# Interleaving the token-mixing tiles with the xn transposes across TensorE, ScalarE and VectorE in the first layernorm phase

A Trainium2 kernel in raw Bass, reviewed for correctness before it was run.

## The reference

~~~python
import numpy as np
import jax
import jax.numpy as jnp
def _softmax(x, axis=-1):
    return jax.nn.softmax(x, axis=axis)
def _gelu(x):
    return jax.nn.gelu(x, approximate=True)
def _silu(x):
    return jax.nn.silu(x)
def _sigmoid(x):
    return jax.nn.sigmoid(x)
def _layernorm(x, axis=-1, eps=1e-05):
    m = jnp.mean(x, axis=axis, keepdims=True)
    v = jnp.var(x, axis=axis, keepdims=True)
    return (x - m) / jnp.sqrt(v + eps)
def _scatter_add(tgt, idx, src, axis=0):
    return tgt.at[idx].add(src)
def _segment_sum(src, seg, n):
    return jax.ops.segment_sum(src, seg, n)
kernel_name = 'mk_early_fusion_d1_tok_img1024_r4_d3165b'
def setup_inputs(seed: int=0):
    np.random.seed(seed)
    _w = jnp.asarray
    def _rec_inputs():
        import jax
        import jax.numpy as jnp
        _rk = jax.random.key(seed)
        x = -0.000125008 + 0.999885 * jax.random.normal(jax.random.fold_in(_rk, 1), (8, 512, 256, 4), jnp.float32)
        txt = -8.03667e-05 + 0.656214 * jax.random.normal(jax.random.fold_in(_rk, 2), (8, 128, 256), jnp.float32)
        return (x, txt)
    x, txt = _rec_inputs()
    def _L0_tok_setup():
        import jax, jax.numpy as jnp
        import numpy as np
        key = jax.random.key(seed)
        k1, k2, k3 = jax.random.split(key, 3)
        B, H, I, O, Dp1 = (4, 512, 256, 256, 4)
        x = jax.random.normal(k1, (B, H, I, Dp1), dtype=jnp.float32)
        weight = 0.1 * jax.random.normal(k2, (O, Dp1), dtype=jnp.float32)
        weighted_sum = 0.1 * jax.random.normal(k3, (O, I), dtype=jnp.float32)
        return {'x': x, 'weight': weight, 'weighted_sum': weighted_sum}
    _L0_tok_all = _L0_tok_setup()
    _L0_tok_in = {k: v for k, v in _L0_tok_all.items() if k in ('weight', 'weighted_sum')}
    del _L0_tok_all
    def _L0_attn_setup():
        import jax, jax.numpy as jnp
        import numpy as np
        B, T, D = (4, 512, 256)
        H, Dh = (16, 64)
        key = jax.random.key(seed)
        ks = jax.random.split(key, 5)
        std_qkv = float(np.sqrt(2.0 / (Dh * D)))
        std_o = float(np.sqrt(2.0 / (D * Dh)))
        return {'x': jax.random.normal(ks[0], (B, T, D), dtype=jnp.float32), 'W_Q': jax.random.normal(ks[1], (H, Dh, D), dtype=jnp.float32) * std_qkv, 'b_Q': jnp.zeros((H, Dh), dtype=jnp.float32), 'W_K': jax.random.normal(ks[2], (H, Dh, D), dtype=jnp.float32) * std_qkv, 'b_K': jnp.zeros((H, Dh), dtype=jnp.float32), 'W_V': jax.random.normal(ks[3], (H, Dh, D), dtype=jnp.float32) * std_qkv, 'b_V': jnp.zeros((H, Dh), dtype=jnp.float32), 'W_O': jax.random.normal(ks[4], (H, D, Dh), dtype=jnp.float32) * std_o, 'b_O': jnp.zeros((D,), dtype=jnp.float32)}
    _L0_attn_all = _L0_attn_setup()
    _L0_attn_in = {k: v for k, v in _L0_attn_all.items() if k in ('W_Q', 'b_Q', 'W_K', 'b_K', 'W_V', 'b_V', 'W_O', 'b_O')}
    del _L0_attn_all
    def _L0_ffn_setup():
        import jax, jax.numpy as jnp
        import numpy as np
        BLOCK = 32
        W_BITS = 4
        ACT_BITS = 16
        def act_qdq(x):
            qmax = 2.0 ** (ACT_BITS - 1) - 1.0
            scale = jnp.maximum(jnp.max(jnp.abs(x)) / qmax, 1e-12)
            return jnp.clip(jnp.round(x / scale), -qmax - 1.0, qmax) * scale
        def fixed_qdq_u16(x):
            scale = 1.0 / 65536.0
            return jnp.clip(jnp.round(x / scale), 0.0, 65535.0) * scale
        def lpbq_dequant(w):
            O, I = w.shape
            qmax = 2.0 ** (W_BITS - 1) - 1.0
            wb = w.reshape(O, I // BLOCK, BLOCK)
            s = jnp.maximum(jnp.max(jnp.abs(wb), axis=-1, keepdims=True) / qmax, 1e-12)
            wq = jnp.clip(jnp.round(wb / s), -qmax - 1.0, qmax) * s
            return wq.reshape(O, I)
        key = jax.random.key(seed)
        k1, k2, k3, k4 = jax.random.split(key, 4)
        B, S, H, I = (2, 1024, 256, 768)
        x = jax.random.normal(k1, (B, S, H), jnp.float32)
        w_gate = jax.random.normal(k2, (I, H), jnp.float32) * 0.02
        w_up = jax.random.normal(k3, (I, H), jnp.float32) * 0.02
        w_down = jax.random.normal(k4, (H, I), jnp.float32) * 0.02
        return {'x': x, 'w_gate': w_gate, 'w_up': w_up, 'w_down': w_down}
    _L0_ffn_all = _L0_ffn_setup()
    _L0_ffn_in = {k: v for k, v in _L0_ffn_all.items() if k in ('w_gate', 'w_up', 'w_down')}
    del _L0_ffn_all
    return {'x': x, 'txt': txt, 'L0_tok_weight': _L0_tok_in['weight'], 'L0_tok_weighted_sum': _L0_tok_in['weighted_sum'], 'L0_attn_W_Q': _L0_attn_in['W_Q'], 'L0_attn_b_Q': _L0_attn_in['b_Q'], 'L0_attn_W_K': _L0_attn_in['W_K'], 'L0_attn_b_K': _L0_attn_in['b_K'], 'L0_attn_W_V': _L0_attn_in['W_V'], 'L0_attn_b_V': _L0_attn_in['b_V'], 'L0_attn_W_O': _L0_attn_in['W_O'], 'L0_attn_b_O': _L0_attn_in['b_O'], 'L0_ffn_w_gate': _L0_ffn_in['w_gate'], 'L0_ffn_w_up': _L0_ffn_in['w_up'], 'L0_ffn_w_down': _L0_ffn_in['w_down']}
def reference(x, txt, L0_tok_weight, L0_tok_weighted_sum, L0_attn_W_Q, L0_attn_b_Q, L0_attn_W_K, L0_attn_b_K, L0_attn_W_V, L0_attn_b_V, L0_attn_W_O, L0_attn_b_O, L0_ffn_w_gate, L0_ffn_w_up, L0_ffn_w_down):
    import jax
    import jax.numpy as jnp
    def _L0_tok_ref(x, weight, weighted_sum):
        import jax, jax.numpy as jnp
        import numpy as np
        return jnp.einsum('bhid,oi,od->bho', x, weighted_sum, weight)
    def _L0_attn_ref(x, W_Q, b_Q, W_K, b_K, W_V, b_V, W_O, b_O):
        import jax, jax.numpy as jnp
        import numpy as np
        B, T, D = (4, 512, 256)
        H, Dh = (16, 64)
        Q = jnp.einsum('btd,hkd->bthk', x, W_Q) + b_Q
        K = jnp.einsum('btd,hkd->bthk', x, W_K) + b_K
        V = jnp.einsum('btd,hkd->bthk', x, W_V) + b_V
        d_head = W_Q.shape[1]
        scores = jnp.einsum('bqhk,bshk->bhqs', Q, K) / jnp.sqrt(jnp.asarray(d_head, x.dtype))
        attn = jax.nn.softmax(scores, axis=-1)
        out_h = jnp.einsum('bhqs,bshk->bqhk', attn, V)
        return jnp.einsum('bqhk,hdk->bqd', out_h, W_O) + b_O
    def _L0_ffn_ref(x, w_gate, w_up, w_down):
        import jax, jax.numpy as jnp
        import numpy as np
        BLOCK = 32
        W_BITS = 4
        ACT_BITS = 16
        def act_qdq(x):
            qmax = 2.0 ** (ACT_BITS - 1) - 1.0
            scale = jnp.maximum(jnp.max(jnp.abs(x)) / qmax, 1e-12)
            return jnp.clip(jnp.round(x / scale), -qmax - 1.0, qmax) * scale
        def fixed_qdq_u16(x):
            scale = 1.0 / 65536.0
            return jnp.clip(jnp.round(x / scale), 0.0, 65535.0) * scale
        def lpbq_dequant(w):
            O, I = w.shape
            qmax = 2.0 ** (W_BITS - 1) - 1.0
            wb = w.reshape(O, I // BLOCK, BLOCK)
            s = jnp.maximum(jnp.max(jnp.abs(wb), axis=-1, keepdims=True) / qmax, 1e-12)
            wq = jnp.clip(jnp.round(wb / s), -qmax - 1.0, qmax) * s
            return wq.reshape(O, I)
        x = act_qdq(x)
        up = act_qdq(x @ lpbq_dequant(w_up).T)
        gate = act_qdq(x @ lpbq_dequant(w_gate).T)
        sig = fixed_qdq_u16(jax.nn.sigmoid(gate))
        gate = act_qdq(gate * sig)
        o = act_qdq(gate * up)
        return o @ lpbq_dequant(w_down).T
    h = _L0_tok_ref(x, L0_tok_weight, L0_tok_weighted_sum)
    h = jnp.concatenate([h, txt], axis=1)
    h = h + _L0_attn_ref(_layernorm(h, axis=-1), L0_attn_W_Q, L0_attn_b_Q, L0_attn_W_K, L0_attn_b_K, L0_attn_W_V, L0_attn_b_V, L0_attn_W_O, L0_attn_b_O)
    h = h + _L0_ffn_ref(_layernorm(h, axis=-1), L0_ffn_w_gate, L0_ffn_w_up, L0_ffn_w_down)
    return h
_drawn_inputs = setup_inputs
def setup_inputs(seed=0):
    import zlib
    import numpy as np
    out = dict(_drawn_inputs(seed))
    spreads = {'L0_attn_b_Q': (0.0, 0.8),
     'L0_attn_b_K': (0.0, 0.8),
     'L0_attn_b_V': (0.0, 0.1),
     'L0_attn_b_O': (0.0, 0.1)}
    factors = {'L0_attn_W_Q': 8.0, 'L0_attn_W_K': 8.0, 'L0_attn_W_V': 8.0}
    for name, (base, spread) in spreads.items():
        noise = np.random.default_rng([zlib.crc32(name.encode()), seed]).standard_normal(out[name].shape)
        drawn = base * np.exp(spread * noise) if base else spread * noise
        out[name] = jnp.asarray(drawn.astype(out[name].dtype))
    for name, factor in factors.items():
        out[name] = (out[name] * factor).astype(out[name].dtype)
    return out
~~~

## The kernel before

This version passed the check below.

Parts that the change does not touch are left out, as marked.

~~~python
import concourse.bass as bass
from concourse import mybir
from contextlib import ExitStack
F32, F16, I16, U16 = mybir.dt.float32, mybir.dt.float16, mybir.dt.int16, mybir.dt.uint16
I32, U32 = mybir.dt.int32, mybir.dt.uint32
ALU = mybir.AluOpType
ACT = mybir.ActivationFunctionType
AX = mybir.AxisListType
RMAX = bass.bass_isa.ReduceOp.max
B = 8
T_IMG, T_TXT = 512, 128
T = T_IMG + T_TXT
TT = T // 128
HT = T // 2
D = 256
KT = D // 128
DC = 4
HEADS, DH = 16, 64
HD = HEADS * DH
PAIRS = HEADS // 2
F = 768
FT = F // 128
BLK = 32
NBLK = FT * D // BLK
LN_EPS = 1e-5
QMAX16, QMAX4 = 32767.0, 7.0
W_SCALE = 8.0
M_UNIT = 32768.0
RING = 4
LEAD = 4
UNITS = B * FT
GC = 1024
NG = FT * B * T // GC
DT = 4
ND = B * TT // DT
class Ready:
    def __init__(self, eng, sem, base=0):
        self.eng, self.sem, self.base, self.n = eng, sem, base, 0
    def __call__(self, ins, wait=True):
        self.n += 1
        ins.then_inc(self.sem, 1)
        if wait:
            self.eng.wait_ge(self.sem, self.base + self.n)
def build(nc, xT, txt, ws, wb, wq, wk, wv, wo, bq, bk, bv, bo, w_up, w_gate, w_down, out):
    ctx = ExitStack()
    with ctx:
        sem = lambda name: ctx.enter_context(nc.semaphore(name))
        start = 16512
        end = 229344
        at = [start]
        def place(name, shape, dt, where=None):
            where = at if where is None else where
            n = mybir.dt.size(dt)
            for k in shape[1:]:
# ... lines 55 to 88 left out
        XB = 2 * KT * T
        x_at = at[0]
        X = place("X", [128, B * XB], F16)
# ... lines 92 to 131 left out
        G = place("G", [128, FT, B * T], F32, a)
# ... lines 133 to 151 left out
        ps = ctx.enter_context(nc.psum_tensor("ps", [128, 8, 512], F32))
# ... lines 153 to 156 left out
        h_dram = nc.dram_tensor("h_scratch", [B, TT, 128, D], F32, kind="Internal").ap()
        u_dram = nc.dram_tensor("u_scratch", [128, FT * B * T], F32, kind="Internal").ap()
        S_SCORE, S_OUT, S_X, S_XI, S_U, S_UM, S_G, S_GM, S_T, S_TM, S_O, S_OM, S_Y, S_TMP, S_RED, S_ALL = (
# ... lines 160 to 170 left out
        vec_chain = sem("vec_chain")
        norm_chain = sem("norm_chain")
        work_full = [sem("work0_full"), sem("work1_full")]
        work_free = [sem("work0_free"), sem("work1_free")]
# ... lines 175 to 200 left out
        START = [("Q", 0, 0), ("K", 0, 1)] + [("max", k, (1 + k) % 2) for k in range(10)] + [("row", 0, 1), ("Q", 1, 0)]
        TAIL = [("inv", 0, 1), ("sum", 0, 0), ("inv", 1, 0), ("O", 0, 1), ("O", 1, 0), ("O", 2, 1), ("O", 3, 0), ("O", 4, 1),
                ("L", 0, 0), ("L", 1, 1), ("L", 2, 0), ("L", 3, 1), ("L", 4, 0)]
        def counted(order, x, upto=None):
            n = 0
            for name, k, y in order:
# ... lines 207 to 210 left out
        def finishing(s):
            return min(s, 2) if isinstance(s, int) else 2
        def slot_base(x, b, s, last=False):
            per_slot = 8 if x == 0 else 7
            short = (3 if x == 0 else 0)
# ... lines 216 to 218 left out
            return counted(START, x) + per_batch * b + before - skipped
        def n_work(b, s, use, i=0, last=False):
            x0, x1 = slot_base(0, b, s, last), slot_base(1, b, s, last)
            if use == "sum":
# ... lines 223 to 238 left out
        TAIL_AFTER_SUM = counted(TAIL, 0) - counted(TAIL, 0, ("sum", 0))
        def slots(body, b, last):
            eng = body.eng
            body(b, 0, 0, False)
            body(b, 1, 1, False)
            with eng.Fori(0, 2) as g:
                body(b, 2 + 2 * g, 0, False)
                body(b, 3 + 2 * g, 1, False)
            body(b, 6, 0, last)
            body(b, 7, 1, last)
# ... lines 249 to 291 left out
        def _(pool):
# ... lines 293 to 311 left out
            def pool_slot(b, s, par, last):
                S = 8 * b + s
# ... lines 314 to 331 left out
            with pool.Fori(0, B - 1) as b:
                slots(pool_slot, b, False)
            slots(pool_slot, B - 1, True)
            def all_max(k):
# ... lines 336 to 350 left out
        def _(pe):
            mm = nc.tensor.matmul
            def tok(b, i):
                pe.wait_ge(x_loaded[i], 16 * (b + 1))
                pe.wait_ge(h_copied, 4 * b + i + 1)
                for n in range(KT * DC):
                    k, d = divmod(n, DC)
                    last = mm(ps[:, i, 0:D], xbuf[i][:, k, d, :], w2[:, k, d, :], start=n == 0, stop=n == KT * DC - 1)
                last.then_inc(tok_done, 1)
            def xn_transposes(b):
                for i in range(TT):
                    pe.wait_ge(xn_ready, TT * b + i + 1)
                    pe.wait_ge(x_lo_ready, TT * b + (1 if i == 4 else 0))
                    for k in range(KT):
                        last = nc.tensor.transpose(ps[:, 4 + i % 4, k * 128:(k + 1) * 128], xn[:, i, k * 128:(k + 1) * 128], ident[:, :])
                    last.then_inc(xt_done, 1)
            pe.wait_ge(w2_ready, KT)
            with pe.Fori(0, LEAD - 1) as b:
                for i in range(4):
                    tok(b, i)
            pe.wait_ge(ident_ready, 2)
            for w in range(3):
                pe.wait_ge(ffn_deq, w + 1)
                for g in range(2):
                    n = 2 * w + g
                    bank = 4 + 2 * (n % 2)
                    if n >= 2:
                        pe.wait_ge(ffn_lo_ready, 2 * (n - 1))
                    for m in range(6):
                        if w < 2:
                            src = ffn_raw[w][:, m * D + g * 128:m * D + (g + 1) * 128]
                            dst = ps[:, bank + m // 3, (m % 3) * 128:(m % 3 + 1) * 128]
                        else:
                            dt_, f = divmod(m, 3)
                            src = ffn_raw[w][:, dt_ * F + (3 * g + f) * 128:dt_ * F + (3 * g + f + 1) * 128]
                            dst = ps[:, bank + dt_, f * 128:(f + 1) * 128]
                        last = nc.tensor.transpose(dst, src, ident[:, :])
                    last.then_inc(ffn_t_done, 1)
            for i in range(4):
                tok(LEAD - 1, i)
            pe.wait_ge(ffn_lo_ready, 12)
            with pe.Fori(0, B - LEAD) as c:
                for i in range(4):
                    tok(c + LEAD, i)
                for k in range(2):
                    xn_transposes(2 * c + k)
            def use(where, fill):
                x, n = where
                pe.wait_ge(work_free[x], n - 1)
                fill(work[x]).then_inc(work_full[x], 1)
            def project(wi, bb, pair):
                def fill(w):
                    n = 0
                    for k in range(KT):
                        for wt, xs in ((w_hi[wi], (0, 1)), (w_lo[wi], (0,))):
                            lhsT = wt[:, k, bass.ds(pair * 128, 128)]
                            for xp in xs:
                                for half in range(2):
                                    last = mm(w[:, half, 0:HT], lhsT, X[:, bass.ds(bb * XB + (xp * KT + k) * T + half * HT, HT)],
                                              start=n < 2, stop=n >= 10)
                                    n += 1
                    return last
                return fill
            def project_v(bb, j):
                if j > 1:
                    pe.wait_ge(v_copied, TT * bb + j - 1)
                n = 0
                for k in range(KT):
                    for xp, wt in ((0, w_hi[2]), (0, w_lo[2]), (1, w_hi[2])):
                        lhsT = X[:, bass.ds(bb * XB + (xp * KT + k) * T + j * 128, 128)]
                        for c in range(2):
                            last = mm(v_bank[j % 2][:, c, :], lhsT, wt[:, k, c * 512:(c + 1) * 512], start=n < 2, stop=n >= 10)
                            n += 1
                last.then_inc(v_projected, 1)
            def max_tile(par, i):
                def fill(w):
                    t, h = divmod(i, 2)
                    for half in range(2):
                        last = mm(w[:, half, 0:HT], qA[par][:, h, t * 128:(t + 1) * 128], kA[par][:, h, half * HT:(half + 1) * HT],
                                  start=True, stop=True)
                    return last
                return fill
            def max_row(w):
                flat = w.rearrange("p a n -> p (a n)")
                for h in range(2):
                    for t in range(TT):
                        last = mm(flat[64 + 32 * h:65 + 32 * h, t * 128:(t + 1) * 128], nmax16[:, 2 * t + h:2 * t + h + 1], ident16[:, :],
                                  start=True, stop=True)
# ... lines 439 to 475 left out
            def pe_slot(b, s, par, last):
                S = 8 * b + s
# ... lines 478 to 488 left out
                for u in range(10):
                    half, j = divmod(u, TT)
                    for h in range(2):
                        pe.wait_ge(prob_ready, n_prob(*back(S, u, 1), h))
                        mm(score[h], kA[par][:, h, j * 128:(j + 1) * 128], qA[par][:, h, half * HT:(half + 1) * HT], start=True, stop=False)
                        mm(score[h], kB[par][0:65, h, j * 128:(j + 1) * 128], qB[par][0:65, h, half * HT:(half + 1) * HT],
                           start=False, stop=True).then_inc(score_ready, 1)
                    if u == 0 and nxt:
                        use(n_work(b, s, "K", last=last), project(1, b + (s + 1) // 8, (s + 1) % 8))
# ... lines 498 to 558 left out
            with pe.Fori(0, B - 1) as b:
                slots(pe_slot, b, False)
                pe_tail(b, False)
            slots(pe_slot, B - 1, True)
            pe_tail(B - 1, True)
# ... lines 564 to 570 left out
                        pe.wait_ge(xl_ready, b + 1)
                    for f in range(FT):
                        pe.wait_ge(unit_copied, (1 - w) * UNITS + FT * b + f + 1)
                        banks = ps[:, 2 * (f % 3):2 * (f % 3) + 2, :]
                        m = 0
                        for k in range(KT):
                            for wt, xs in ((ffn_hi[w], (0, 1)), (ffn_lo[w], (0,))):
                                for xp in xs:
                                    for half in range(2):
                                        last = mm(banks[:, half, 0:HT], wt[:, k * F + f * 128:k * F + (f + 1) * 128],
                                                  X[:, bass.ds(b * XB + (xp * KT + k) * T + half * HT, HT)], start=m < 2, stop=m >= 10)
                                        m += 1
                        last.then_inc(unit_done, 1)
            pe.wait_ge(unit_copied, 3 + 2 * UNITS)
            with pe.Fori(0, ND // 2) as c:
                for k in range(2):
                    n = 2 * c + k
                    pe.wait_ge(ol_ready, n + 1)
                    for j in range(DT):
                        pe.wait_ge(y_ready, DT * n)
                        m = 0
                        for f in range(FT):
                            for ot, wt in ((oh, ffn_hi[2]), (oh, ffn_lo[2]), (ol, ffn_hi[2])):
                                last = mm(ps[:, 4 * k + j, 0:D], ot[k][:, f, j * 128:(j + 1) * 128], wt[:, f * D:(f + 1) * D],
                                          start=m == 0, stop=m == 3 * FT - 1)
                                m += 1
                        last.then_inc(y_done, 1)
        @block.scalar
        def _(act):
            fn = nc.scalar.activation
            for i, w in enumerate((wq, wk, wv)):
                act.dma_start(w_raw[i][:, :].rearrange("p (k n) -> p k n", k=KT), w.rearrange("(k p) n -> p k n", p=128)).then_inc(attn_w_loaded, 16)
            act.dma_start(w_raw[3][:, :].rearrange("p (k n) -> p k n", k=PAIRS), wo.rearrange("(k p) n -> p k n", p=128)).then_inc(wo_loaded, 16)
            for i, bias in enumerate((bq, bk, bv)):
                act.dma_start(b_raw[:, i, :], bias).then_inc(bias_loaded, 16)
                if i < 2:
                    act.dma_start(b_second[:, i, :], bias[64:128, :]).then_inc(bias_loaded, 16)
            act.dma_start(bo_row[:, :], bo.unsqueeze(0).to_broadcast([128, D])).then_inc(bias_loaded, 16)
            for i, w in enumerate((w_up, w_gate, w_down)):
                act.dma_start(ffn_raw[i][:, :].rearrange("p (k n) -> p k n", k=(FT, FT, KT)[i]), w.rearrange("(k p) n -> p k n", p=128)).then_inc(ffn_w_loaded, 16)
            for b in range(B):
                act.dma_start(h_all[:, b * TT + TT - 1, :], txt[b]).then_inc(txt_loaded, 16)
            def copy_h(b):
                for i in range(4):
                    act.wait_ge(tok_done, 4 * b + i + 1)
                    fn(h_all[:, bass.ds(b * TT + i, 1), :].rearrange("p a d -> p (a d)"), ps[:, i, 0:D], ACT.Copy).then_inc(h_copied, 1)
            def split_x(b):
                for i in range(TT):
                    act.wait_ge(xt_done, TT * b + i + 1)
                    dst = X[:, bass.ds(b * XB, KT * T)].rearrange("p (k t) -> p k t", k=KT)[:, :, i * 128:(i + 1) * 128]
                    fn(dst, ps[:, 4 + i % 4, 0:D].rearrange("p (k t) -> p k t", k=KT), ACT.Copy).then_inc(x_hi_ready, 1)
            act.sem_inc(h_copied, 4)
            with act.Fori(0, LEAD - 2) as b:
                copy_h(b)
            act.wait_ge(wmul_ready, 1)
            for i in range(4):
                dst = w_hi[i][:, :, :].rearrange("p k n -> p (k n)") if i < 3 else wo_hi[:, :, :].rearrange("p k n -> p (k n)")
                fn(dst, w_raw[i][:, :], ACT.Copy, scale=wmul[:, i:i + 1]).then_inc(w_hi_ready, 1)
            copy_h(LEAD - 2)
            for w in range(3):
                for g in range(2):
                    n = 2 * w + g
                    bank = 4 + 2 * (n % 2)
                    act.wait_ge(ffn_t_done, n + 1)
                    for m in range(2):
                        if w < 2:
                            dst = ffn_hi[w][:, g * F + m * 384:g * F + (m + 1) * 384]
                            src = ps[:, bank + m, 0:384]
                        else:
                            dst = ffn_hi[w][:, :].rearrange("p (f n) -> p f n", n=D)[:, 3 * g:3 * g + 3, m * 128:(m + 1) * 128]
                            src = ps[:, bank + m, 0:384].rearrange("p (f n) -> p f n", n=128)
                        fn(dst, src, ACT.Copy, scale=wmul[:, 4 + w:5 + w]).then_inc(ffn_hi_ready, 1)
            copy_h(LEAD - 1)
            act.wait_ge(w_lo_ready, 4)
            with act.Fori(0, B - LEAD) as c:
                copy_h(c + LEAD)
                for k in range(2):
                    split_x(2 * c + k)
            act.wait_ge(x_lo_ready, TT * B)
            act.sem_inc(prob_ready, 20)
            def hi_part(dst, wi, sem_hi, where, P, pair, par):
                x, n = where
                act.wait_ge(work_full[x], n)
                for h in range(2):
                    fn(dst[par][0:64, h, :].rearrange("p (a n) -> p a n", a=2), work[x][64 * h:64 * h + 64, :, 0:HT], ACT.Identity,
                       bias=b_scaled[64 * h:64 * h + 64, wi, bass.ds(pair, 1)]).then_inc(sem_hi, 1)
            def move_rows(where, par):
                x, n = where
                act.wait_ge(work_full[x], n)
                for h in range(2):
                    flat = work[x].rearrange("p a n -> p (a n)")
                    ins = fn(qB[par][64:65, h, :], flat[64 + 32 * h:65 + 32 * h, 0:T], ACT.Copy)
                    ins.then_inc(work_free[x] if h else row_chain, 1)
            def copy_v(bb, j):
                act.wait_ge(v_projected, TT * bb + j + 1)
                fn(v_all[:, j, :], v_bank[j % 2].rearrange("p a n -> p (a n)"), ACT.Copy).then_inc(v_copied, 1)
            def o_high(b, pair, where):
                x, n = where
                act.wait_ge(work_free[x], n)
                act.wait_ge(work_full[1], slot_base(1, b, 0) - 2)
                fn(o_hi[:, bass.ds(pair, 1), :].rearrange("p a t -> p (a t)"), o_norm[:, :], ACT.Identity,
                   bias=b_scaled[:, 2, bass.ds(pair, 1)]).then_inc(o_hi_ready, 1)
            def copy_sums(S, where):
                x, n = where
                act.wait_ge(inverted, S)
                act.wait_ge(work_full[x], n)
                fn(sums[:, :], work[x][:, 0, 0:HT], ACT.Copy).then_inc(work_free[x], 1)
            def save_output(S, par):
                act.wait_ge(av_done, n_av(S, 9))
                fn(o_raw[par][:, :].rearrange("p (a n) -> p a n", a=2), av, ACT.Copy).then_inc(av_saved, 1)
            def stage_v(S, pair, par):
                act.wait_ge(av_done, 10 * S)
                act.wait_ge(v_copied, TT * (S // 8 + 1))
                fn(v_pair[par][:, :, :], v_all[:, :, bass.ds(pair * 128, 128)], ACT.Copy).then_inc(v_staged, 1)
            def act_slot(b, s, par, last):
                S = 8 * b + s
                nxt = not (last and isinstance(s, int) and s == 7)
                ahead = nxt and not (last and isinstance(s, int) and s == 6)
                finish = not (isinstance(s, int) and s == 0)
                other = 1 - par
# ... lines 691 to 737 left out
            with act.Fori(0, B - 1) as b:
                slots(act_slot, b, False)
                act_tail(b, False)
            slots(act_slot, B - 1, True)
            act_tail(B - 1, True)
# ... lines 743 to 779 left out
        def _(dve):
# ... lines 781 to 784 left out
            for k in range(KT):
                v.tensor_tensor(w2[:, k, :, :], ws_sb[:, k, :].unsqueeze(1).to_broadcast([128, DC, D]), wb_sb[:, :, :], ALU.mult).then_inc(w2_ready, 1)
            step(v.memset(ones[:, :], 1.0), wait=False)
            dve.wait_ge(attn_w_loaded, 48)
            for i in range(3):
                step(v.tensor_reduce(amax[:, i:i + 1], w_raw[i][:, :], op=ALU.max, axis=AX.X, apply_absolute_value=True), wait=False)
            dve.wait_ge(wo_loaded, 16)
            step(v.tensor_reduce(amax[:, 3:4], w_raw[3][:, :], op=ALU.max, axis=AX.X, apply_absolute_value=True), wait=False)
            dve.wait_ge(bias_loaded, 96)
            step(v.tensor_reduce(bmax[:, :], b_raw[:, :, :], op=ALU.max, axis=AX.X, apply_absolute_value=True), wait=False)
            dve.wait_ge(ffn_w_loaded, 48)
            for i in range(3):
                step(v.tensor_reduce(blk_max[:, i, :], ffn_raw[i][:, :].rearrange("p (n c) -> p n c", c=BLK), op=ALU.max, axis=AX.X,
                                     apply_absolute_value=True), wait=i == 2)
            step(v.tensor_reduce(amax[:, 4:7], blk_max[:, :, :], op=ALU.max, axis=AX.X))
            v.scalar_tensor_tensor(amax[:, 0:3], bmax[:, :], 1.0 / 16, amax[:, 0:3], ALU.mult, ALU.max).then_inc(amax_ready, 1)
            dve.wait_ge(amax_reduced, 1)
            step(v.tensor_scalar(amax_all[:, 0:7], amax_all[:, 0:7], 1e-30, None, ALU.max))
            step(v.tensor_scalar(pow2[:, 0:7].bitcast(U32), amax_all[:, 0:7].bitcast(U32), 0x7F800000, None, ALU.bitwise_and))
            step(v.reciprocal(wmul[:, 0:7], pow2[:, 0:7]))
            v.tensor_scalar(wmul[:, 0:7], wmul[:, 0:7], W_SCALE, None, ALU.mult).then_inc(wmul_ready, 1)
            dve.wait_ge(wmul_ready, 1)
            for i in range(3):
                step(v.tensor_scalar(b_scaled[:, i, :], b_raw[:, i, :], wmul[:, i:i + 1], None, ALU.mult), wait=False)
            for i in range(2):
                step(v.tensor_scalar(b_second[:, i, :], b_second[:, i, :], wmul[0:64, i:i + 1], None, ALU.mult), wait=False)
            step(v.scalar_tensor_tensor(S_SCORE, pow2[:, 0:1], 1.0 / (W_SCALE * W_SCALE * DH ** 0.5), pow2[:, 1:2], ALU.mult, ALU.mult), wait=False)
            step(v.scalar_tensor_tensor(S_OUT, pow2[:, 2:3], 1.0 / (W_SCALE * W_SCALE), pow2[:, 3:4], ALU.mult, ALU.mult))
            step(v.tensor_scalar(blk_s[:, :, :], blk_max[:, :, :], 1.0 / QMAX4, 1e-12, ALU.mult, ALU.max))
            step(v.reciprocal(blk_r[:, :, :], blk_s[:, :, :]))
            for i in range(3):
                w3 = ffn_raw[i][:, :].rearrange("p (n c) -> p n c", c=BLK)
                q3 = ffn_q[:, :].rearrange("p (n c) -> p n c", c=BLK)
                step(v.tensor_tensor(w3, w3, blk_r[:, i, :].unsqueeze(2).to_broadcast([128, NBLK, BLK]), ALU.mult))
                step(v.tensor_scalar(ffn_q[:, :], ffn_raw[i][:, :], QMAX4, -QMAX4 - 1, ALU.min, ALU.max))
                v.tensor_tensor(w3, q3, blk_s[:, i, :].unsqueeze(2).to_broadcast([128, NBLK, BLK]), ALU.mult).then_inc(ffn_deq, 1)
                dve.wait_ge(ffn_deq, i + 1)
            for i in range(4):
                dve.wait_ge(w_hi_ready, i + 1)
                hi = w_hi[i][:, :, :].rearrange("p k n -> p (k n)") if i < 3 else wo_hi[:, :, :].rearrange("p k n -> p (k n)")
                lo = w_lo[i][:, :, :].rearrange("p k n -> p (k n)") if i < 3 else wo_lo[:, :, :].rearrange("p k n -> p (k n)")
                v.scalar_tensor_tensor(lo, w_raw[i][:, :], wmul[:, i:i + 1], hi, ALU.mult, ALU.subtract).then_inc(w_lo_ready, 1)
            for w in range(3):
                for g in range(2):
                    n = 2 * w + g
                    bank = 4 + 2 * (n % 2)
                    for m in range(2):
                        dve.wait_ge(ffn_hi_ready, 2 * n + m + 1)
                        if w < 2:
                            view = lambda t: t[:, g * F + m * 384:g * F + (m + 1) * 384]
                            src = ps[:, bank + m, 0:384]
                        else:
                            view = lambda t: t[:, :].rearrange("p (f n) -> p f n", n=D)[:, 3 * g:3 * g + 3, m * 128:(m + 1) * 128]
                            src = ps[:, bank + m, 0:384].rearrange("p (f n) -> p f n", n=128)
                        v.scalar_tensor_tensor(view(ffn_lo[w]), src, wmul[:, 4 + w:5 + w], view(ffn_hi[w]), ALU.mult, ALU.subtract).then_inc(ffn_lo_ready, 1)
            NORM = 2 + 3 + 12
            def row_stats(n, tile):
                link = Ready(dve, norm_chain, NORM * n)
                for j in range(TT):
                    ins = v.bn_stats(bn6[:, j, :], tile(j))
                link(ins)
                v.memset(rs[:, 2, :], 0.0)
                for j in range(TT):
                    ins = v.bn_aggr(bn2[:, j, :], bn6[:, j, :])
                link(ins)
                y, vh, t, u = (rs[:, i, :] for i in range(4))
                var = bn2[:, :, 1]
                link(v.tensor_scalar(u, var, LN_EPS, None, ALU.add))
                link(v.tensor_scalar(t.bitcast(U32), u.bitcast(U32), 1, None, ALU.logical_shift_right))
                v.tensor_scalar(vh, u, 0.5, None, ALU.mult)
                link(v.tensor_scalar(y.bitcast(I32), t.bitcast(I32), -1.0, 1597463007.0, ALU.mult, ALU.add))
                for _ in range(3):
                    link(v.tensor_tensor(t, y, y, ALU.mult))
                    link(v.tensor_tensor(t, t, vh, ALU.mult))
                    link(v.tensor_scalar(t, t, -1.0, 1.5, ALU.mult, ALU.add))
                    link(v.tensor_tensor(y, y, t, ALU.mult))
                assert link.n == NORM
            def normalise(dst, src, ready):
                for j in range(TT):
                    v.tensor_scalar(dst[:, j, :], src(j), bn2[:, j, 0:1], rs[:, 0, j:j + 1], ALU.subtract, ALU.mult).then_inc(ready, 1)
            h_tile = lambda b, j: h_all[:, bass.ds(b * TT + j, 1), :].rearrange("p a d -> p (a d)")
            def stats1(b):
                dve.wait_ge(h_copied, 4 * (b + 2))
                dve.wait_ge(xn_ready, TT * b)
                row_stats(b, lambda j: h_tile(b, j))
            def normalise1(b):
                dve.wait_ge(xt_done, TT * b)
                normalise(xn, lambda j: h_tile(b, j), xn_ready)
            def low_x(b):
                part = lambda hl, j: X[:, bass.ds(b * XB + hl * KT * T, KT * T)].rearrange("p (k t) -> p k t", k=KT)[:, :, j * 128:(j + 1) * 128]
                for j in range(TT):
                    dve.wait_ge(x_hi_ready, TT * b + j + 1)
                    v.tensor_tensor(part(1, j), ps[:, 4 + j % 4, 0:D].rearrange("p (k t) -> p k t", k=KT), part(0, j), ALU.subtract).then_inc(x_lo_ready, 1)
            dve.wait_ge(txt_loaded, 16 * B)
            stats1(0)
            with dve.Fori(0, B - 1) as b:
                normalise1(b)
                stats1(b + 1)
                low_x(b)
            normalise1(B - 1)
            low_x(B - 1)
            dve.wait_ge(x_lo_ready, TT * B)
            dve.wait_ge(xn_ready, TT * B)
            for par in range(2):
                v.memset(kB[par][64:65, :, :], M_UNIT).then_inc(unit_ready, 1)
            def low_part(Pq, where, wi, par, pair):
                x, n = where
                hi, sem_hi = ((qA, q_hi_ready), (kA, k_hi_ready))[wi]
                dst, rows = ((qA, slice(64, 128)), (kB, slice(0, 64)))[wi]
                for h in range(2):
                    bias = b_second if h else b_scaled
                    dve.wait_ge(sem_hi, 2 * Pq + h + 1)
                    ins = v.scalar_tensor_tensor(dst[par][rows, h, :].rearrange("p (a n) -> p a n", a=2), work[x][64 * h:64 * h + 64, :, 0:HT],
                                                 bias[0:64, wi, bass.ds(pair, 1)],
                                                 hi[par][0:64, h, :].rearrange("p (a n) -> p a n", a=2), ALU.add, ALU.subtract)
                    ins.then_inc(work_free[x] if h else prep_chain, 1)
                if wi == 0:
                    v.tensor_copy(qB[par][0:64, :, :], qA[par][0:64, :, :]).then_inc(prep_chain, 1)
                else:
                    v.tensor_copy(kA[par][64:128, :, :], kA[par][0:64, :, :]).then_inc(qk_ready, 1)
            def low_parts(Pq, where_q, where_k, par, pair):
                low_part(Pq, where_q, 0, par, pair)
                low_part(Pq, where_k, 1, par, pair)
            def maximum(where, i):
                x, n = where
                dve.wait_ge(work_full[x], n)
                v.tensor_reduce(nmax[:, i:i + 1], work[x][:, :, 0:HT], op=ALU.max, axis=AX.XY, negate=True).then_inc(work_free[x], 1)
            def to_unit(last_where):
                x, n = last_where
                dve.wait_ge(work_free[x], n)
                v.tensor_scalar(nmax16[:, :], nmax[:, :], 1.0 / M_UNIT, None, ALU.mult).then_inc(nmax_ready, 1)
            def invert_sums(where):
                x, n = where
                dve.wait_ge(work_free[x], n)
                v.reciprocal(inv[:, :], sums[:, :]).then_inc(inverted, 1)
            def scale_output(b, pair, par, where):
                x, n = where
                dve.wait_ge(work_full[x], n)
                dve.wait_ge(av_saved, 8 * b + pair + 1)
                dve.wait_ge(o_lo_ready, 8 * b + pair)
                two = lambda t: t.rearrange("p (a n) -> p a n", a=2)
                v.tensor_tensor(two(o_norm[:, :]), two(o_raw[par][:, :]), work[x][:, :, 0:HT], ALU.mult).then_inc(work_free[x], 1)
            def o_low(b, pair):
                dve.wait_ge(o_hi_ready, 8 * b + pair + 1)
                one = lambda t: t[:, bass.ds(pair, 1), :].rearrange("p a t -> p (a t)")
                v.scalar_tensor_tensor(one(o_lo), o_norm[:, :], b_scaled[:, 2, bass.ds(pair, 1)], one(o_hi), ALU.add, ALU.subtract).then_inc(o_lo_ready, 1)
            def dve_slot(b, s, par, last):
                S = 8 * b + s
# ... lines 933 to 952 left out
            def dve_tail(b, last):
# ... lines 954 to 966 left out
                dve.wait_ge(work_free[x], n)
                row_stats(B + b, lambda j: h2[:, j, :])
                dve.wait_ge(work_full[0], slot_base(0, b, 0))
                normalise(xn2, lambda j: h2[:, j, :], xn2_ready)
                dve.wait_ge(xn2_ready, TT * (b + 1))
                v.tensor_reduce(xmax[:, bass.ds(b, 1)], xn2[:, :, :], op=ALU.max, axis=AX.XY, apply_absolute_value=True).then_inc(x2_max, 1)
# ... lines 973 to 978 left out
            with dve.Fori(0, B - 1) as b:
                slots(dve_slot, b, False)
                dve_tail(b, False)
            slots(dve_slot, B - 1, True)
            dve_tail(B - 1, True)
            scale_link = Ready(dve, scale_chain)
            def tensor_max(k, parts):
                for n, p in enumerate(parts):
                    ins = v.tensor_reduce(sc[:, 30 + n:31 + n], p, op=ALU.max, axis=AX.X)
                    if n < len(parts) - 1:
                        scale_link(ins, wait=False)
                ins.then_inc(red_ready, 1)
                dve.wait_ge(red_done, k + 1)
                return [sc[:, 18 + 2 * k + n:19 + 2 * k + n] for n in range(len(parts))]
            def quant_scale(top, unit, scale, mult):
                scale_link(v.tensor_scalar(S_TMP, top, unit, 1.0 / QMAX16, ALU.mult, ALU.mult))
                scale_link(v.tensor_scalar(scale, S_TMP, 1e-12, None, ALU.max))
                scale_link(v.reciprocal(S_ALL, scale))
                ins = v.tensor_scalar(mult, S_ALL, unit, None, ALU.mult)
                return ins
            dve.wait_ge(x2_max, B)
            top, = tensor_max(0, [xmax[:, :]])
# ... lines 1001 to 1005 left out
            def quantise_x(b):
                dve.wait_ge(xl_ready, b)
                v.tensor_scalar(xq[:, :], X32[:, bass.ds(b * (XB // 2), KT * T)], S_XI, None, ALU.mult).then_inc(xq_chain, 1)
                dve.wait_ge(xq_chain, b + 1)
                part = lambda hl: X[:, bass.ds(b * XB + hl * KT * T, KT * T)]
                v.tensor_copy(part(0), xq[:, :]).then_inc(xh_ready, 1)
                dve.wait_ge(xh_ready, b + 1)
# ... lines 1013 to 1045 left out
            scale_link(quant_scale(u_top, S_RED, S_U, S_UM))
            scale_link(v.tensor_scalar(S_RED, S_G, 1.0 / 65536, None, ALU.mult))
            quant_scale(p_top, S_RED, S_T, S_TM).then_inc(scales_ready, 1)
            dve.sem_inc(t_ready, 2)
# ... lines 1050 to 1059 left out
            top, = tensor_max(3, [omax[:, :]])
            scale_link(v.tensor_scalar(S_RED, S_T, S_U, None, ALU.mult))
            scale_link(quant_scale(top, S_RED, S_O, S_OM))
            v.scalar_tensor_tensor(S_Y, pow2[:, 6:7], 1.0 / W_SCALE, S_O, ALU.mult, ALU.mult).then_inc(scales_ready, 1)
            dve.wait_ge(scales_ready, 4)
            def quantise_o(n, k):
                dve.wait_ge(ol_ready, n)
                dve.wait_ge(y_done, DT * n)
                v.tensor_scalar(oq[:, :, :], G[:, :, bass.ds(n * DT * 128, DT * 128)], S_OM, None, ALU.mult).then_inc(oq_ready, 1)
                dve.wait_ge(oq_ready, n + 1)
                v.tensor_copy(oh[k][:, :, :], oq[:, :, :]).then_inc(oh_ready, 1)
# ... lines 1071 to 1087 left out
def kernel(**inputs):
# ... lines 1089 to 1091 left out
    n = {k: np.asarray(v) for k, v in inputs.items()}
    pairs = lambda b: b.reshape(PAIRS, 128).T
    arrays = {
        "x_t": n["x"].reshape(B, T_IMG // 128, 128, KT, 128, DC).transpose(0, 1, 4, 3, 5, 2),
# ... lines 1096 to 1110 left out
    arrays = {k: np.ascontiguousarray(v) for k, v in arrays.items()}
    nc = bacc.Bacc("TRN2", target_bir_lowering=False, num_devices=1)
    args = [nc.dram_tensor(k, v.shape, mybir.dt.from_np(v.dtype), kind="ExternalInput").ap() for k, v in arrays.items()]
    out = nc.dram_tensor("out", (B, T, D), F32, kind="ExternalOutput").ap()
# ... lines 1115 to 1118 left out
~~~

## The change

The steady loop of the first phase handled four token-mixing tiles and then two batches of transposes. The change splits the tiles into pairs, two before each transpose batch, on TensorE and ScalarE alike, so that transposes and their evacuation start sooner. On VectorE, `low_x(b)` moves into the gap between the `bn_stats` of the next batch and the wait for their result, so that useful work covers that latency.

~~~diff
--- before.py
+++ after.py
@@ -389,11 +389,11 @@
             for i in range(4):
                 tok(LEAD - 1, i)
             pe.wait_ge(ffn_lo_ready, 12)
             with pe.Fori(0, B - LEAD) as c:
-                for i in range(4):
-                    tok(c + LEAD, i)
                 for k in range(2):
+                    tok(c + LEAD, 2 * k)
+                    tok(c + LEAD, 2 * k + 1)
                     xn_transposes(2 * c + k)
             def use(where, fill):
                 x, n = where
                 pe.wait_ge(work_free[x], n - 1)
@@ -609,10 +609,10 @@
             for i, w in enumerate((w_up, w_gate, w_down)):
                 act.dma_start(ffn_raw[i][:, :].rearrange("p (k n) -> p k n", k=(FT, FT, KT)[i]), w.rearrange("(k p) n -> p k n", p=128)).then_inc(ffn_w_loaded, 16)
             for b in range(B):
                 act.dma_start(h_all[:, b * TT + TT - 1, :], txt[b]).then_inc(txt_loaded, 16)
-            def copy_h(b):
-                for i in range(4):
+            def copy_h(b, tiles=range(4)):
+                for i in tiles:
                     act.wait_ge(tok_done, 4 * b + i + 1)
                     fn(h_all[:, bass.ds(b * TT + i, 1), :].rearrange("p a d -> p (a d)"), ps[:, i, 0:D], ACT.Copy).then_inc(h_copied, 1)
             def split_x(b):
                 for i in range(TT):
@@ -642,10 +642,10 @@
                         fn(dst, src, ACT.Copy, scale=wmul[:, 4 + w:5 + w]).then_inc(ffn_hi_ready, 1)
             copy_h(LEAD - 1)
             act.wait_ge(w_lo_ready, 4)
             with act.Fori(0, B - LEAD) as c:
-                copy_h(c + LEAD)
                 for k in range(2):
+                    copy_h(c + LEAD, (2 * k, 2 * k + 1))
                     split_x(2 * c + k)
             act.wait_ge(x_lo_ready, TT * B)
             act.sem_inc(prob_ready, 20)
             def hi_part(dst, wi, sem_hi, where, P, pair, par):
@@ -837,13 +837,15 @@
                             view = lambda t: t[:, :].rearrange("p (f n) -> p f n", n=D)[:, 3 * g:3 * g + 3, m * 128:(m + 1) * 128]
                             src = ps[:, bank + m, 0:384].rearrange("p (f n) -> p f n", n=128)
                         v.scalar_tensor_tensor(view(ffn_lo[w]), src, wmul[:, 4 + w:5 + w], view(ffn_hi[w]), ALU.mult, ALU.subtract).then_inc(ffn_lo_ready, 1)
             NORM = 2 + 3 + 12
-            def row_stats(n, tile):
+            def row_stats(n, tile, between=lambda: None):
                 link = Ready(dve, norm_chain, NORM * n)
                 for j in range(TT):
                     ins = v.bn_stats(bn6[:, j, :], tile(j))
-                link(ins)
+                link(ins, wait=False)
+                between()
+                dve.wait_ge(norm_chain, NORM * n + 1)
                 v.memset(rs[:, 2, :], 0.0)
                 for j in range(TT):
                     ins = v.bn_aggr(bn2[:, j, :], bn6[:, j, :])
                 link(ins)
@@ -862,12 +864,12 @@
             def normalise(dst, src, ready):
                 for j in range(TT):
                     v.tensor_scalar(dst[:, j, :], src(j), bn2[:, j, 0:1], rs[:, 0, j:j + 1], ALU.subtract, ALU.mult).then_inc(ready, 1)
             h_tile = lambda b, j: h_all[:, bass.ds(b * TT + j, 1), :].rearrange("p a d -> p (a d)")
-            def stats1(b):
+            def stats1(b, between=lambda: None):
                 dve.wait_ge(h_copied, 4 * (b + 2))
                 dve.wait_ge(xn_ready, TT * b)
-                row_stats(b, lambda j: h_tile(b, j))
+                row_stats(b, lambda j: h_tile(b, j), between)
             def normalise1(b):
                 dve.wait_ge(xt_done, TT * b)
                 normalise(xn, lambda j: h_tile(b, j), xn_ready)
             def low_x(b):
@@ -878,10 +880,9 @@
             dve.wait_ge(txt_loaded, 16 * B)
             stats1(0)
             with dve.Fori(0, B - 1) as b:
                 normalise1(b)
-                stats1(b + 1)
-                low_x(b)
+                stats1(b + 1, between=lambda: low_x(b))
             normalise1(B - 1)
             low_x(B - 1)
             dve.wait_ge(x_lo_ready, TT * B)
             dve.wait_ge(xn_ready, TT * B)
~~~

## The check

The check is the build for the chip, then a run in the instruction-level simulator with its race detector on. The run must end, and the outputs must be finite and agree with the reference within bounds. The ways it can end:

A. it passes
B. a data race: two accesses to the same memory (SBUF, PSUM or DRAM) that nothing orders, a PSUM bank conflict among them
C. a semaphore race: a wait that different increments can meet, or an increment or clear that is not ordered with a wait and can change what the wait sees
D. deadlock or hang: instructions wait on each other for ever, whether the build finds the cycle, the simulator stops, or the run times out
E. NaN or inf turns up in an output or on the way
F. wrong values: finite, but they differ from the reference by more than the check allows
G. a read of memory that was never written or still holds another tile's data, or an access out of bounds
H. the build refuses the kernel: no space, an operand or instruction that the hardware rules do not allow, or a check of the builder such as low-precision accumulation
I. the chip stops the program with an error

## The review, before the run

**Least trusted place: the three-engine order in the last trip, c = 3.** Each engine runs its stream in order and meets the others only through semaphores (the Trainium skill, "Trainium Architecture — The Big Picture"). Any moved wait therefore has to be checked against what the other two streams do before it.

Totals for `h_copied`:
- `act.sem_inc(h_copied, 4)` gives 4, and batches 0 to 3 bring it to 20.
- Each trip c adds 4 for batch c + 4, so trips 0 to 2 reach 32.
- `stats1(n)` waits for `4 * (n + 2)`, which means all four image tiles of batch n are copied.

The old order copied all of batch c + 4 before `split_x(2c)`. The new order copies tiles 2 and 3 only after `split_x(2c)`. On TensorE, `tok(c + LEAD, 2)` and `tok(c + LEAD, 3)` likewise come after `xn_transposes(2c)`.

VectorE for b = 2c runs `normalise1(2c)`, then `stats1(2c+1)`, with `low_x(2c)` inside it. The wait on `h_copied` for batch 2c + 1 still precedes `low_x(2c)`:
- c = 0, 1, 2 need batches 1, 3, 5, all copied in an earlier trip or before the loop. Safe.
- Odd b = 2c + 1 needs batch 2c + 2. At c = 2 that is batch 6, whose tiles 2 and 3 are copied before `split_x(5)`. Safe.
- c = 3, b = 6 needs batch 7, which is the batch c + 4 of this same trip. Its wait is for 36.

Trip c = 3 by engine:
- ScalarE: `copy_h(7, (0, 1))` brings `h_copied` to 34. `split_x(6)` then needs `xt_done` 31 to 35. Only afterwards can `copy_h(7, (2, 3))` supply 35 and 36.
- TensorE: `xn_transposes(6)` does tiles 0 to 3 in banks 4 to 7 with `x_lo_ready` at 30. Tile 4 reuses bank 4 and waits on `TT * b + (1 if i == 4 else 0)` = 31. `tok(7, 2)` and `tok(7, 3)` stand behind it.
- VectorE: `normalise1(6)` finishes, then `stats1(7)` stops at `dve.wait_ge(h_copied, 4 * (b + 2))`, which is 36. The increment of `x_lo_ready` to 31 belongs to `low_x(6)`, which `between()` calls only after that wait and the `bn_stats`.

The cycle closes. VectorE waits for `h_copied` 36 with 34 present. ScalarE waits for `xt_done` 35 with 34 present. TensorE waits for `x_lo_ready` 31 with 30 present. Moving `low_x` ahead of the `norm_chain` wait does not help, because it is still behind the `h_copied` wait. No other visible code increments these three semaphores in this phase. The old order escaped because `h_copied` reached 36 before `split_x(6)` began.

**Other points checked**
- `norm_chain`: `link(ins, wait=False)` still counts one. The explicit wait on `NORM * n + 1` equals the former one, and `assert link.n == NORM` still holds at 17.
- `rs` and `bn2` reuse: `dve.wait_ge(xn_ready, TT * b)` still precedes the writes, so `normalise1` has finished reading them.
- `low_x` inside the gap reads PSUM banks 4 to 7 and the high part of `X`, and writes the low part of `X`. It touches none of `bn6`, `bn2` or `rs`, so it adds no race.
- Token banks 0 to 3: `pe.wait_ge(h_copied, 4 * b + i + 1)` still means that tile i of the previous batch was copied. Tile order is unchanged, so `tok_done` counts still match ScalarE's waits.
- Transpose banks: tiles 0 to 3 wait for all of `low_x(b - 1)`, and tile 4 waits for the first `low_x(b)`. No bank overlap appears.
- `row_stats(B + b, ...)` in the tail uses the empty default `between`, so it is unaffected.
- Shapes, dtypes, placement and arithmetic are unchanged. No new operand is built and no unwritten memory is read.

Chances: A 3%, B 1%, C 1%, D 93%, E 0.5%, F 0.5%, G 0.5%, H 0.5%, I 0%.

Forecast: D

## The result

The version deadlocked.

~~~text
DeadlockException: Deadlock detected!
simulate(): machine quiescent with 9 timeline(s) still parked — deadlock:
  core 0 I-10733: parked on SemWait { wait: SyncWait { sync_type: semaphore, id: 116, ant_name: Some("xn_ready"), wait_mode: sem_ge_reg, wait_value: None, wait_reg: Some("Pool_tmp_376") }, receive_overhead_ns: 8 }
  core 0 I-10867: parked on SemWait { wait: SyncWait { sync_type: semaphore, id: 117, ant_name: Some("xt_done"), wait_mode: sem_ge_reg, wait_value: None, wait_reg: Some("Activation_tmp_6098") }, receive_overhead_ns: 4 }
  core 0 I-10988: parked on SemWait { wait: SyncWait { sync_type: semaphore, id: 115, ant_name: Some("h_copied"), wait_mode: sem_ge_reg, wait_value: None, wait_reg: Some("DVE_tmp_8798") }, receive_overhead_ns: 11 }
  core 0 I-1757: parked on DeviceAcquire { device: Engine { engine: PE, component: WAIT_STAGE }, role: OTHER, parts: DeviceParts { mask: 65535, mode: 0 } }
  core 0 I-1757: parked on SemWait { wait: SyncWait { sync_type: semaphore, id: 119, ant_name: Some("x_lo_ready"), wait_mode: sem_ge_reg, wait_value: None, wait_reg: Some("PE_tmp_1729") }, receive_overhead_ns: 29 }
  core 0 I-1758: parked on DeviceAcquire { device: Engine { engine: PE, component: WAIT_STAGE }, role: OTHER, parts: DeviceParts { mask: 65535, mode: 0 } }
  core 0 I-1761: parked on DeviceAcquire { device: Engine { engine: PE, component: WAIT_STAGE }, role: OTHER, parts: DeviceParts { mask: 65535, mode: 0 } }
  core 0 I-210: parked on SemWait { wait: SyncWait { sync_type: semaphore, id: 121, ant_name: Some("h_stored"), wait_mode: sem_ge_imm, wait_value: Some(128), wait_reg: None }, receive_overhead_ns: 0 }
  Core 0: DVE waits for ACT, ACT waits for PE, PE waits for DVE.
  The program has branches, so an instruction said to be still to come may never run.
  Core 0: DVE is stuck at I-10988 (FusedRegOps, just before kernel.py:844): h_copied (Sem115) is 34 and must be >= 36. ACT I-6041 (Activation, kernel.py:616) adds 1 on each pass of its loop, and ACT is stuck in that loop at I-10867; 3 more instructions would add to it.
  Core 0: ACT is stuck at I-10867 (FusedRegOps, just before kernel.py:621): xt_done (Sem117) is 34 and must be >= 35. PE I-1734 (Matmult, kernel.py:365) adds 1 on each pass of its loop, and PE is stuck in that loop at I-1757; 9 more instructions would add to it.
  Core 0: PE is stuck at I-1757 (Matmult, kernel.py:365): x_lo_ready (Sem119) is 30 and must be >= 31. DVE I-8850 (TensorTensor, kernel.py:879) adds 1 on each pass of its loop, and DVE is stuck in that loop at I-10988; 9 more instructions would add to it.
[cut]
~~~

## The repair

A later version passed the same check. Against the failing version:

~~~diff
--- before.py
+++ after.py
@@ -873,21 +873,24 @@
                 dve.wait_ge(xt_done, TT * b)
                 normalise(xn, lambda j: h_tile(b, j), xn_ready)
             def low_x(b):
                 part = lambda hl, j: X[:, bass.ds(b * XB + hl * KT * T, KT * T)].rearrange("p (k t) -> p k t", k=KT)[:, :, j * 128:(j + 1) * 128]
                 for j in range(TT):
                     dve.wait_ge(x_hi_ready, TT * b + j + 1)
                     v.tensor_tensor(part(1, j), ps[:, 4 + j % 4, 0:D].rearrange("p (k t) -> p k t", k=KT), part(0, j), ALU.subtract).then_inc(x_lo_ready, 1)
             dve.wait_ge(txt_loaded, 16 * B)
             stats1(0)
-            with dve.Fori(0, B - 1) as b:
+            with dve.Fori(0, B - 2) as b:
                 normalise1(b)
                 stats1(b + 1, between=lambda: low_x(b))
+            normalise1(B - 2)
+            low_x(B - 2)
+            stats1(B - 1)
             normalise1(B - 1)
             low_x(B - 1)
             dve.wait_ge(x_lo_ready, TT * B)
             dve.wait_ge(xn_ready, TT * B)
             for par in range(2):
                 v.memset(kB[par][64:65, :, :], M_UNIT).then_inc(unit_ready, 1)
             def low_part(Pq, where, wi, par, pair):
                 x, n = where
                 hi, sem_hi = ((qA, q_hi_ready), (kA, k_hi_ready))[wi]
~~~

## Why

**The fault.** The change delays the copies of token tiles 2 and 3 until after a transpose batch. VectorE, before it supplies what that batch needs, still waits for all four tiles. The clash occurs only in the last trip, c = 3.

ScalarE's new order inside `with act.Fori(0, B - LEAD) as c:` is
`copy_h(c + LEAD, (2 * k, 2 * k + 1))` then `split_x(2 * c + k)`. TensorE mirrors it, with `tok(c + LEAD, 2 * k)` and `tok(c + LEAD, 2 * k + 1)` before `xn_transposes(2 * c + k)`.

**Order at c = 3, each engine in its own stream:**
- VectorE, b = 6: `normalise1(6)`, then `stats1(7)`, which opens with `dve.wait_ge(h_copied, 4 * (b + 2))`. For batch 7 this needs 36. The calls to `bn_stats` and then `between()`, which is `low_x(6)`, come after that wait.
- ScalarE: the seed 4, batches 0 to 6 (28) and tiles 0 and 1 of batch 7 make `h_copied` 34. Next in its stream is `split_x(6)`, and tiles 2 and 3 come after that.
- TensorE: tiles 0 to 3 of `xn_transposes(6)` bring `xt_done` from 30 to 34. Tile 4 reuses bank 4 and waits for `x_lo_ready` at `TT * b + 1` = 31. `low_x(5)` left it at 30.

So VectorE waits for ScalarE, whose missing copies stand behind `split_x(6)`. ScalarE's last tile there waits for `xt_done` 35, which TensorE must supply. TensorE waits for `x_lo_ready` 31, which stands behind VectorE's own wait. The tool reports these numbers: 34 of 36, 34 of 35, 30 of 31. The `xn_ready` and `h_stored` waits that the tool also prints are not part of the three-engine cycle it names.

**Why earlier trips pass.** The first batch of trips 0, 1 and 2 makes VectorE wait for batches 1, 3 and 5, which were complete before the trip began. The second batch of a trip waits for batch 2c + 2. At c = 2 that is batch 6, whose tiles 2 and 3 are copied before `split_x(5)`. At c = 3 the first batch needs batch 7, which the same trip is still producing.

**What is not the cause.** The version before the change also ran `stats1(b + 1)` ahead of `low_x(b)`. It was safe because all of batch 7 was copied before `split_x(6)`. Moving `low_x` in front of the `norm_chain` wait leaves it behind the `h_copied` wait, so it neither creates nor breaks the cycle.

By the same reasoning the split on ScalarE alone would close this cycle. The split on TensorE alone would close another one, already in trip 0. TensorE would wait for `x_lo_ready` 1 at tile 4 of `xn_transposes(0)`, VectorE in `low_x(0)` for `x_hi_ready` 1, and ScalarE in `copy_h(4)` for `tok_done` 19, whose `tok(4, 2)` stands behind that transpose batch. Neither was run alone.

**The repair.** `with dve.Fori(0, B - 2) as b:` stops the fused order after b = 5. The peeled lines then run `normalise1(B - 2)`, `low_x(B - 2)`, `stats1(B - 1)`. Now `low_x(6)` comes before the wait for 36. Its first increment lifts `x_lo_ready` to 31, TensorE finishes tile 4, ScalarE finishes `split_x(6)` and copies tiles 2 and 3, and `h_copied` reaches 36.

This removes the cycle itself and does not hide it from the check. `normalise1(B - 2)` is the same work at the same place, only written outside the loop. `normalise1(B - 1)` and `low_x(B - 1)` are unchanged. What is given up is `low_x(6)` as the work that fills the gap after the `bn_stats` of batch 7.

The evidence does not show what time either version saves.

## On a chip

Yes, it would hang on a chip too. The three engines wait on semaphores that only one another can raise, and the Trainium skill, "Debugging Trainium Hangs", lists unsatisfiable semaphore waits as a cause of hangs and describes the execute ending in a timeout. This rests on the code and that page; no chip run is shown.

## The review in hindsight

The review was right, in the letter and in the three semaphores. The deciding step was to write the streams of TensorE, ScalarE and VectorE side by side for the last trip, with `h_copied` counted from its seed: "VectorE waits for `h_copied` 36 with 34 present. ScalarE waits for `xt_done` 35 with 34 present. TensorE waits for `x_lo_ready` 31 with 30 present." The tool printed the same values.

Checking c = 0 to 2 separately mattered, because those trips pass and a look at the first trip alone would have closed the suspicion. The review also asked whether moving `low_x` into `between()` broke the cycle, and noted that it still stands behind the `h_copied` wait. No real flaw shows in the parts the run touched.

## What to carry to other kernels

When a loop on one engine is split or reordered, take every wait on another engine that asked for the whole of the old block and check where its last increment now stands. Count the first, a middle and the last trip with real values: here the lookahead for the first batch of a trip shrank from three batches at c = 0 to none at c = 3, so the earlier trips hid the cycle. When work that another engine needs is moved into a gap, check whether it now stands ahead of the wait that closes the cycle; here it did not. Peeling the last trip, with the increments ahead of that wait, removed the cycle here; any such new order has to be counted through and run again.
